# A change to a kernel

A Trainium2 kernel in raw Bass. Each change is traced through the code before it is run; then its result is given, and at the end why.

## The inputs

From the reference program:

~~~python
kernel_name = 'mk_conv_seq_d4_conv_nchw128_r2_a26876'
~~~

The reference program's inputs, by name, type and shape:

~~~text
x: float32 [4, 64, 32, 32]
L0_conv_w1: float32 [64, 64]
L0_conv_b1: float32 [64]
L0_conv_w2: float32 [64, 64]
L0_conv_b2: float32 [64]
L0_conv_w3: float32 [64, 64]
L0_conv_b3: float32 [64]
L0_conv_wd1: float32 [64, 64]
L0_conv_bd1: float32 [64]
L0_conv_wd2: float32 [64, 64]
L0_conv_bd2: float32 [64]
L0_conv_alpha: float32 []
L1_conv_w1: float32 [64, 64, 3, 3]
L1_conv_alpha1: float32 [1]
L1_conv_gamma1: float32 [64]
L1_conv_beta1: float32 [64]
L1_conv_w2: float32 [64, 64, 3, 3]
L1_conv_alpha2: float32 [1]
L1_conv_gamma2: float32 [64]
L1_conv_beta2: float32 [64]
L2_conv_w1: float32 [64, 64, 3, 3]
L2_conv_w2: float32 [64, 64, 3, 3]
L2_conv_gamma1: float32 [64]
L2_conv_beta1: float32 [64]
L2_conv_mean1: float32 [64]
L2_conv_var1: float32 [64]
L2_conv_gamma2: float32 [64]
L2_conv_beta2: float32 [64]
L2_conv_mean2: float32 [64]
L2_conv_var2: float32 [64]
L3_conv_w1: float32 [16, 64]
L3_conv_g1: float32 [16]
L3_conv_b1: float32 [16]
L3_conv_x_min: float32 [16, 4]
L3_conv_x_max: float32 [16, 4]
L3_conv_y_min: float32 [16, 4]
L3_conv_y_max: float32 [16, 4]
L3_conv_g2: float32 [64]
L3_conv_b2: float32 [64]
~~~

## The kernel

This version passes the check below. Parts that the changes do not touch are left out, as marked.

~~~python
from contextlib import ExitStack
import concourse.bass as bass
from concourse import mybir
F32 = mybir.dt.float32
BF16 = mybir.dt.bfloat16
F32R = mybir.dt.float32r
ALU = mybir.AluOpType
ACT = mybir.ActivationFunctionType
AX = mybir.AxisListType
NB, C, H, W = 4, 64, 32, 32
S2 = W // 2
HW = H * W
HALF = H * S2
JT = HW // 128
PITCH = S2 + 1
PAD = 1 + (H + 2) * PITCH + 1
OC, BOX = 16, 4
EPS = 1e-5
MAGIC = 12582912.0
QN, QP = -4.0, 3.0
LEVELS = 15.0
LSQ_G = float((C * C * 9 * QP) ** -0.5)
(P_B1, P_B2, P_B3, P_BD1, P_BD2, P_ALPHA, P_LA, P_L1G, P_L1B, P_L2G, P_L2B, P_L2M, P_L2V, P_G1, P_BT1,
 P_G2, P_BT2, P_XMAX, P_XMIN, P_YMAX, P_YMIN, P_W1) = (
    0, 1, 2, 3, 4, 5, 6, 8, 10, 12, 14, 16, 18, 20, 21, 22, 38, 54, 118, 182, 246, 310)
P_COLS = 326
K_ID, K_AVG2, K_AVG8, K_AVGQ, K_IR, K_IR1, K_JW, K_JW1, K_MASK = 0, 128, 256, 384, 512, 544, 576, 608, 640
K_COLS = 644
WA_COLS = 640
NA, NBW = 384, 192
WARM = 10
RELU_DVE = (0, 8)
D_AFTER = 5
H_BANK, HT_BANK, AVG_BANK = 6, 4, 5
BANKS = ((6, 4, 5, 0), (7, 1, 2, 3))
LAG = 2
def c_after(b):
    return 2
def b_after(b):
    return 1 if b == 0 else 0
def attention_uses():
    uses = [("C", 0), ("B", 0)]
    for b in range(NB):
        for t in range(JT):
            uses.append(("S", b * JT + t))
            if b == 0 and t == 0:
                uses.append(("D", 0))
            if b + 1 < NB and t in (b_after(b), c_after(b), D_AFTER):
                uses.append(({b_after(b): "B", c_after(b): "C", D_AFTER: "D"}[t], b + 1))
    return uses
def build(nc, x, wa, wconv, par, cst, out):
    uses = attention_uses()
    by_act, by_dve = [], []
    for n, (kind, _) in enumerate(uses):
        by_act.append((by_act[-1] if by_act else 0) + (kind != "D"))
        by_dve.append((by_dve[-1] if by_dve else 0) + (kind == "D"))
    act_after = {u: by_act[n] for n, u in enumerate(uses)}
    slot_of = {u: n % 3 for n, u in enumerate(uses)}
    with ExitStack() as ctx:
        def sb(name, shape, dt=F32):
            return ctx.enter_context(nc.sbuf_tensor(name, [128] + shape, dt))
        def sem(name):
            return ctx.enter_context(nc.semaphore(name))
        def sems(name, n):
            return [sem(f"{name}{i}") for i in range(n)]
        parm = sb("parm", [P_COLS])
        consts = sb("consts", [K_COLS])
        ident_bf = sb("ident_bf", [128], BF16)
        wq = sb("wq", [4, 6, 128], F32R)
        img = sb("img", [2, NB, PAD], F32R)
        spin = sb("spin", [512], BF16)
        y1 = sb("y1", [NB, HALF])
        box_t = sb("box_t", [3, C * H])
        rows_w = sb("rows_w", [OC, BOX * H])
# ... lines 75 to 79 left out
        nb2 = sb("nb2", [1])
        bd = sb("bd", [1])
# ... lines 82 to 111 left out
        def sa(name, shape, dt=F32):
            return att.enter_context(nc.sbuf_tensor(name, [128] + shape, dt))
        xd = sa("xd", [NB, HALF])
        b32 = sa("b32", [2, HW])
        c32 = sa("c32", [2, HALF])
        d32 = sa("d32", [2, JT, C])
        dz = sa("dz", [4, C])
        probs = sa("probs", [3, HW])
        nmax = sa("nmax", [NB * JT])
        zsum = sa("zsum", [NB * JT])
        rz = sa("rz", [NB * JT])
        wbc = sa("wbc", [256])
        wdd = sa("wdd", [WA_COLS - 256])
        wds = sa("wds", [128])
        wval = sa("wval", [C])
        b3b = sa("b3b", [128])
        brow = sa("brow", [C])
        att.close()
        cols_blk = sb("cols_blk", [C, NB, W])
        y2 = sb("y2", [NB, HALF])
        y3 = sb("y3", [NB, HALF])
        tmp = sb("tmp", [2, HALF])
        tmpo = sb("tmpo", [2, HALF])
        x15 = sb("x15", [NB, HALF])
        q_in = sb("q_in", [2, HALF], BF16)
        xi = sb("xi", [NB, HALF], BF16)
        hs = sb("hs", [HALF])
        hblk = sb("hblk", [OC, 128])
        edge_buf = [rows_w[:].rearrange("q o n -> q (o n)")] + [box_t[:, i, :] for i in range(3)]
        xf, fo, ts = (box_t[:, i, :].rearrange("q (o n) -> q o n", o=OC) for i in range(3))
        ps = ctx.enter_context(nc.psum_tensor("ps", [128, 8, 512], F32))
        def slot(u):
            n = slot_of[u]
            return ps[:, 2 * n:2 * n + 2, :].rearrange("q a n -> q (a n)")
        y_of = (y1, y2, y3)
        def image(part, b, kh=1, ds=0, q=slice(0, 128)):
            first = 1 + PITCH * kh + ds
            return img[q, part, b, first:first + H * PITCH].rearrange("q (r s) -> q r s", s=PITCH)[:, :, 0:S2]
        def as_rows(t):
            return t.rearrange("q (r s) -> q r s", s=S2)
        x_in = sems("x_in", NB)
        par_in, wa_in, cst_in, wconv_in = (sem(n) for n in ("par_in", "wa_in", "cst_in", "wconv_in"))
        w_sum, w_fold, w_val, biases = (sem(n) for n in ("w_sum", "w_fold", "w_val", "biases"))
        warm_zero, b_first = sem("warm_zero"), sem("b_first")
        wdd_in, edge_sum, edge_clip = sem("wdd_in"), sem("edge_sum"), sem("edge_clip")
        act_step, d_done = sem("act_step"), sem("d_done")
        bc_ready, d_ready, s_ready = sem("bc_ready"), sem("d_ready"), sem("s_ready")
        max_ready, rz_ready, dz_ready, pv_done = sem("max_ready"), sem("rz_ready"), sem("dz_ready"), sem("pv_done")
# ... lines 160 to 179 left out
            "f_stat", "f_avg", "f_sqr", "f_vavg", "f_ve", "f_sqrt", "f_bias", "f_scale", "f_add", "f_out"))
        chain = sem("dve_chain")
        pchain = sem("pool_chain")
        stored, f_out_dve = sem("stored"), sem("f_out_dve")
        warm = spin[:]
        block = ctx.enter_context(nc.Block())
        @block.sync
        def _(sp):
            sp.dma_start(xd[:, 0, :], x[:, 0:HALF]).then_inc(x_in[0], 16)
            sp.dma_start(xd[:, 1, :], x[:, HALF:2 * HALF]).then_inc(x_in[1], 16)
            sp.dma_start(consts[:], cst).then_inc(cst_in, 16)
            for b in range(2, NB):
                sp.dma_start(xd[:, b, :], x[:, b * HALF:(b + 1) * HALF]).then_inc(x_in[b], 16)
            sp.dma_start(wraw[:].rearrange("q k n -> q (k n)"), wconv).then_inc(wconv_in, 16)
            for g in range(4):
                by_dve_relu = sum(o < 4 * (g + 1) for o in RELU_DVE)
                sp.wait_ge(f_out, 4 * (g + 1) - by_dve_relu)
                sp.wait_ge(f_out_dve, by_dve_relu)
                sp.dma_start(out[:, 512 * g:512 * (g + 1)],
                             fo[:, 4 * g:4 * g + 4, :].rearrange("q o n -> q (o n)")).then_inc(stored, 16)
            sp.wait_ge(stored, 64)
        @block.tensor
        def _(pe):
            mm = nc.tensor.matmul
            pe.wait_ge(warm_zero, 1)
            for _ in range(WARM):
                mm(ps[:, 6, :], warm[:, 0:128], warm, start=True, stop=True)
            def wait_slot(n):
                if n >= 3:
                    if uses[n - 3][0] == "D":
                        pe.wait_ge(d_done, by_dve[n - 3])
                    else:
                        pe.wait_ge(act_step, by_act[n - 3])
                        if n == 4:
                            pe.wait_ge(b_first, 1)
            def project(n, kind, b):
                pe.wait_ge(x_in[b], 16)
                wait_slot(n)
                o = slot((kind, b))
                if kind == "C":
                    mm(o[:, 0:HALF], wbc[:, 128:256], xd[:, b, :], start=True, stop=True).then_inc(bc_ready, 1)
                    return
                if kind == "D" and b == 0:
                    pe.wait_ge(w_val, 1)
                if kind == "D":
                    for i in range(JT // 2):
                        for p in range(2):
                            q = slice(64 * p, 64 * p + 64)
                            last = mm(o[:, 512 * p + 64 * i:512 * p + 64 * i + 64],
                                      xd[q, b, 128 * i:128 * i + 128], wval[q, :], start=True, stop=True)
                    last.then_inc(d_ready, 1)
                    return
                for p in range(2):
                    q = slice(64 * p, 64 * p + 64)
                    last = mm(o[:, 512 * p:512 * p + 512], wbc[q, 0:128], xd[q, b, :], start=True, stop=True)
                last.then_inc(bc_ready, 1)
            def scores(n, g):
                b, t = divmod(g, JT)
                if g == 0:
                    pe.wait_ge(act_step, 1)
                    pe.wait_ge(b_first, 1)
                elif g == JT // 2:
                    pe.wait_ge(act_step, 2)
                elif t == 0:
                    pe.wait_ge(act_step, act_after[("B", b)])
                    pe.wait_ge(act_step, act_after[("C", b)])
                wait_slot(n)
                o = slot(("S", g))
                j = slice(128 * t, 128 * t + 128)
                for p in range(2):
                    q = slice(64 * p, 64 * p + 64)
                    last = mm(o[:, 512 * p:512 * p + 512], b32[q, b % 2, j], c32[q, b % 2, :], start=True, stop=True)
                last.then_inc(s_ready, 1)
            def values(g):
                b, t = divmod(g, JT)
                y = ps[:, 6 + b % 2, :]
                if t == 0:
                    if b >= 2:
                        pe.wait_ge(gen[0], b - 1)
                    mm(y, wds[:], xd[:, b, :], start=True, stop=False)
                pe.wait_ge(dz_ready, g + 1)
                for p in range(2):
                    last = mm(y[64 * p:64 * p + 64, :], dz[:, g % 4, :], probs[:, g % 3, 512 * p:512 * p + 512],
                              start=False, stop=t == JT - 1)
                last.then_inc(pv_done, 1)
            pe.wait_ge(wa_in, 16)
            for n, (kind, i) in enumerate(uses):
                if kind == "S":
                    scores(n, i)
                    if i == 0:
                        pe.wait_ge(w_sum, 2)
                        mm(ps[:, 7, 0:64], wdd[0:64, 0:128], wds[0:64, 0:64], start=True, stop=True)
                        mm(ps[:, 7, 64:128], b3b[0:64, :], wds[0:64, 0:64], start=True, stop=True).then_inc(w_fold, 1)
                    if i >= LAG:
                        values(i - LAG)
                else:
                    project(n, kind, i)
            def arrived(k, b, part):
                if k == 3:
                    pe.wait_ge(q_ready, b + 1)
                else:
                    pe.wait_ge((hi_done, lo_done)[part], NB * k + b + 1)
            def main_taps(k, b, part, begin=True):
                arrived(k, b, part)
                for kh in range(3):
                    mm(ps[:, BANKS[k % 2][b], :], wq[:, k, kh, :], image(part, b, kh),
                       start=begin and part == kh == 0, stop=False)
            def side_taps(k, even, odd, begin=False, stop=False):
                n, down = (3, 0) if k < 2 else (2, 1)
                last = (1 if k < 3 else 0, n - 1)
                for part in range(last[0] + 1):
                    for a in range(n):
                        end = stop and (part, a) == last
                        o = mm(ps[:, BANKS[k % 2][odd], :], wq[64:128, k, 3 + a, :],
                               image(part, odd, a + down, -1, slice(64, 128)),
                               start=begin and part == a == 0, stop=end)
                        e = mm(ps[:, BANKS[k % 2][even], :], wq[0:64, k, 3 + a, :],
                               image(part, even, a, 1, slice(0, 64)), start=False, stop=end)
                done = conv_done[k] if stop else sides_done
                o.then_inc(done, 1)
                e.then_inc(done, 1)
            swaps = [0]
            def swap_images():
                swaps[0] += 2
                pe.wait_ge(sides_done, swaps[0])
            def convolve(k, b, begin=True):
                main_taps(k, b, 0, begin)
                main_taps(k, b, 1, begin)
            def convolve_rest(k):
                side_taps(k, 0, 1)
                convolve(k, 2)
                swap_images()
                side_taps(k, 1, 0, stop=True)
                arrived(k, 3, 0)
                arrived(k, 3, 1)
                side_taps(k, 2, 3, begin=True)
                convolve(k, 3, begin=False)
                swap_images()
                side_taps(k, 3, 2, stop=True)
            def keep_busy(n, bank):
                for _ in range(n):
                    mm(ps[:, bank, :], ident_bf[:], spin[:], start=True, stop=True)
            def average(k):
                spare = BANKS[1 - k][3]
                keep_busy(4, spare)
                pe.wait_ge(bn_mv[k], 1)
                mm(ps[:, BANKS[1 - k][0], 0:2], consts[:, K_AVG2:K_AVG2 + 128], mv[:, k, :],
                   start=True, stop=True).then_inc(bn_avg[k], 1)
                keep_busy((9, 15)[k], spare)
            pe.wait_ge(wq_ready[0], 5)
# ... lines 330 to 335 left out
            values(NB * JT - 1)
            pe.wait_ge(act_step, act_after[("S", NB * JT - 1)])
            convolve(0, 1)
            convolve_rest(0)
# ... lines 340 to 357 left out
            def residual(b, s):
                col = xi[:, b, :].rearrange("q (r s) -> q r s", s=S2)[:, :, s]
                pick = ident_bf[:].rearrange("q (p o x) -> q p o x", p=2, x=BOX)
                for x_ in range(BOX):
                    last = mm(ps[32 * x_:32 * x_ + 32, BANKS[1][b], 32 * s:32 * s + 32], col, pick[:, :, :, x_],
                              start=True, stop=True)
                return last
            def bottleneck(b):
                pe.wait_ge(xi_ready, b + 1)
                for i in range(3):
                    last = mm(ps[32 * b:32 * b + 32, H_BANK, :], wp[:, i, :], xi[:, b, :], start=i == 0, stop=i == 2)
                return last
            def residuals(b, h):
                for s in range(8 * h, 8 * h + 8):
                    last = residual(b, s)
                last.then_inc(xt_ready, 1)
# ... lines 374 to 387 left out
            pe.wait_ge(h_mv, 1)
            mm(ps[:, AVG_BANK, 0:2], consts[:, K_AVG8:K_AVG8 + 128], hmv[:], start=True, stop=True).then_inc(h_avg, 1)
            keep_busy(3, BANKS[0][3])
            pe.wait_ge(h_var, 1)
            mm(ps[:, HT_BANK, 0:1], consts[:, K_AVG8:K_AVG8 + 128], h_v[:], start=True, stop=True).then_inc(h_vavg, 1)
            residuals(2, 0)
            residuals(2, 1)
# ... lines 395 to 407 left out
            def box_rows(g):
                pe.wait_ge(xf_ready, g + 1)
                for o in range(4 * g, 4 * g + 4):
                    last = mm(ps[:, BANKS[1][g], 128 * (o % 4):128 * (o % 4) + 128], hblk[:, o, :], rows_w[:, o, :],
                              start=True, stop=True)
                last.then_inc(t_ready, 1)
            def box_columns(g):
                pe.wait_ge(ts_act, g + 1)
                for o in range(4 * g, 4 * g + 4):
                    for x_ in range(BOX):
                        last = mm(ps[32 * x_:32 * x_ + 32, BANKS[0][g], 128 * (o % 4):128 * (o % 4) + 128],
                                  ts[:, o, 32 * x_:32 * x_ + 32],
                                  cols_blk[:, BOX * o + x_].rearrange("q b j -> q (b j)"), start=True, stop=True)
                last.then_inc(f_ready, 1)
            box_rows(0)
# ... lines 423 to 430 left out
            avg, means, variances = consts[:, K_AVGQ:K_AVGQ + 128], ps[:, BANKS[1][0], 0:OC], ps[:, BANKS[1][1], 0:OC]
            mm(means, avg, st2[:, :, 1], start=True, stop=False)
            mm(means, avg, st2[:, :, 4], start=False, stop=True).then_inc(f_avg, 1)
            mm(variances, avg, st2[:, :, 2], start=True, stop=False)
            mm(variances, avg, st2[:, :, 5], start=False, stop=False)
            pe.wait_ge(f_sqr, 1)
            mm(variances, avg, f_sq[:, :, 0], start=False, stop=False)
            mm(variances, avg, f_sq[:, :, 1], start=False, stop=True).then_inc(f_vavg, 1)
        @block.scalar
        def _(act):
            act.dma_start(wbc[:], wa[:, 0:256]).then_inc(wa_in, 16)
            act.dma_start(parm[:], par).then_inc(par_in, 16)
            act.dma_start(wdd[:], wa[:, 256:WA_COLS]).then_inc(wdd_in, 16)
            def run(o, i, f, **kw):
                return nc.scalar.activation(o, i, f, **kw)
            def b_out(b):
                act.wait_ge(bc_ready, 2 * b + 1)
                run(b32[:, b % 2, :], slot(("B", b)), ACT.Identity, bias=parm[:, P_B1:P_B1 + 1]).then_inc(act_step, 1)
            def c_out(b):
                act.wait_ge(bc_ready, 2 * b + 2)
                run(c32[:, b % 2, :], slot(("C", b))[:, 0:HALF], ACT.Identity, bias=nb2[:], scale=-1.0)\
                    .then_inc(act_step, 1)
            def exponentials(g):
                act.wait_ge(max_ready, g + 1)
                if g >= 3:
                    act.wait_ge(pv_done, g - 2)
                run(probs[:, g % 3, :], slot(("S", g)), ACT.Exp, bias=nmax[:, g:g + 1], scale=-1.0,
                    accum_out=zsum[:, g:g + 1]).then_inc(act_step, 1)
            def image_out(k, b, src, func, **kw):
                run(image(0, b), as_rows(src), func, **kw).then_inc(hi_done, 1)
                run(y_of[k][:, b, :], src, func, **kw).then_inc(gen[k], 1)
            def block0_out(b):
                act.wait_ge(pv_done, JT * (b + 1))
                image_out(0, b, ps[:, 6 + b % 2, :], ACT.Identity, bias=bd[:])
            act.wait_ge(warm_zero, 1)
            run(zsum[:, 0:1], warm[:, 0:1], ACT.Exp)
            act.wait_ge(par_in, 16)
            act.wait_ge(biases, 2)
            act.wait_ge(bc_ready, 1)
            run(c32[:, 0, :], slot(("C", 0))[:, 0:HALF], ACT.Identity, bias=nb2[:], scale=-1.0).then_inc(act_step, 1)
            act.wait_ge(bc_ready, 2)
            run(b32[:, 0, HALF:HW], slot(("B", 0))[:, HALF:HW], ACT.Identity, bias=parm[:, P_B1:P_B1 + 1])\
                .then_inc(act_step, 1)
            for kind, i in uses:
                if kind != "S":
                    continue
                b, t = divmod(i, JT)
                exponentials(i)
                if b + 1 < NB:
                    if t == b_after(b):
                        b_out(b + 1)
                    if t == c_after(b):
                        c_out(b + 1)
                if t == 4 and b >= 1:
                    block0_out(b - 1)
                if i == NB * JT - 3:
                    act.wait_ge(wconv_in, 16)
                    run(wraw[:, 2:4, 0:512], wraw[:, 2:4, 0:512], ACT.Tanh).then_inc(tanh_done, 1)
            block0_out(NB - 1)
            act.wait_ge(ev_var, 1)
            run(ev_rstd[:], ev_var_r[:], ACT.Sqrt).then_inc(ev_sqrt, 1)
            act.wait_ge(bn_var[0], 1)
            run(bn_rstd[:, 0:1], bn_recip[:, 0:1], ACT.Sqrt).then_inc(bn_sqrt[0], 1)
            act.wait_ge(bn_ready[0], 2)
            for b in range(NB):
                image_out(1, b, ps[:, BANKS[0][b], :], ACT.Relu, bias=bn_b[:, 0:1], scale=bn_a[:, 0:1])
            act.wait_ge(cols_ready, 1)
            for b in range(NB):
                run(cols_blk[:, :, b, :], box_t[:, 2, :].rearrange("q (k j) -> q k j", j=W), ACT.Copy,
                    scale=consts[:, K_MASK + b:K_MASK + b + 1]).then_inc(cols_placed, 1)
            act.wait_ge(bn_var[1], 1)
            run(bn_rstd[:, 1:2], bn_recip[:, 1:2], ACT.Sqrt).then_inc(bn_sqrt[1], 1)
            act.wait_ge(bn_ready[1], 2)
            act.wait_ge(ev_ready, 1)
            def inner(b):
                act.wait_ge(conv_done[2], b + 1)
                if b < 2:
                    act.wait_ge(gen[2], b + 3)
                else:
                    act.wait_ge(q_ready, b - 1)
                run(tmp[:, b % 2, :], ps[:, BANKS[0][b], :], ACT.Relu, bias=ev_bias[:, 0:1], scale=ev_scale[:, 0:1])\
                    .then_inc(q_relu, 1)
            def outer_out(b):
                act.wait_ge(sum_ready, b + 1)
                image_out(2, b, tmp[:, b % 2, :], ACT.Relu, bias=bn_b[:, 1:2])
            def scaled(b):
                act.wait_ge(gen[2], b + 1)
                run(x15[:, b, :], y3[:, b, :], ACT.Identity, bias=ev_bias[:, 1:2], scale=LEVELS)\
                    .then_inc(x15_ready, 1)
# ... lines 520 to 531 left out
            def x_out(b):
                act.wait_ge(xt_ready, 2 * (b + 1))
                run(xf[:, :, 32 * b:32 * b + 32], ps[:, BANKS[1][b], :].rearrange("q (j o) -> q o j", o=OC), ACT.Copy,
                    scale=1.0 / LEVELS).then_inc(xf_ready, 1)
            def rows_out(g):
                act.wait_ge(t_ready, g + 1)
                run(ts[:, 4 * g:4 * g + 4, :].rearrange("q o n -> q (o n)"), ps[:, BANKS[1][g], :], ACT.Copy)\
                    .then_inc(ts_act, 1)
            x_out(0)
            x_out(1)
            act.wait_ge(h_ve, 1)
            run(h_rstd[:], h_recip[:], ACT.Sqrt).then_inc(h_sqrt, 1)
            act.wait_ge(h_ab, 2)
            run(hs[:].rearrange("q (s r) -> q r s", r=H), ps[:, H_BANK, :].rearrange("q (r s) -> q r s", s=S2),
                ACT.Relu, bias=h_b[:], scale=h_a[:]).then_inc(h_ready, 1)
            x_out(2)
            act.wait_ge(hblk_zero, 1)
            act.wait_ge(tr_ready, 1)
            for q in range(2):
                rows = slice(32 * q, 32 * q + 32)
                run(hblk[rows, :, rows], ps[rows, HT_BANK, :].rearrange("q (m o) -> q o m", o=OC), ACT.Copy)\
                    .then_inc(hblk_act, 1)
            x_out(3)
            for g in range(4):
                rows_out(g)
            act.wait_ge(f_ve, 1)
            run(f_rstd[:], f_recip[:], ACT.Sqrt).then_inc(f_sqrt, 1)
            act.wait_ge(f_bias, 1)
            for o in range(OC):
                if o not in RELU_DVE:
                    act.wait_ge(f_add, o + 1)
                    run(fo[:, o, :], fo[:, o, :], ACT.Relu, bias=f_b[:, o:o + 1]).then_inc(f_out, 1)
        @block.vector
        def _(dve):
            V = nc.vector
            links = [0]
            def link(ins):
                links[0] += 1
                ins.then_inc(chain, 1)
                dve.wait_ge(chain, links[0])
            V.memset(warm, 0.0).then_inc(warm_zero, 1)
            images = img[:].rearrange("q i b n -> q (i b) n").bitcast(F32)
            V.memset(images[:, :, 0:1 + PITCH], 0.0).then_inc(borders_zero, 1)
            V.memset(images[:, :, PAD - 1 - PITCH:PAD], 0.0).then_inc(borders_zero, 1)
            V.memset(images[:, :, 2 * PITCH:2 * PITCH + H * PITCH].rearrange("q i (r s) -> q i r s", s=PITCH)[:, :, :, 0], 0.0)\
                .then_inc(borders_zero, 1)
            dve.wait_ge(par_in, 16)
            V.tensor_scalar(nb2[:], parm[:, P_B2:P_B2 + 1], -1.0, None, ALU.mult).then_inc(biases, 1)
            V.tensor_tensor(bd[:], parm[:, P_BD1:P_BD1 + 1], parm[:, P_BD2:P_BD2 + 1], ALU.add).then_inc(biases, 1)
            V.tensor_copy(b3b[:], parm[:, P_B3:P_B3 + 1].to_broadcast([128, 128])).then_inc(w_sum, 1)
            def first_half_of_b():
                dve.wait_ge(bc_ready, 2)
                V.tensor_scalar(b32[:, 0, 0:HALF], slot(("B", 0))[:, 0:HALF], parm[:, P_B1:P_B1 + 1], None, ALU.add)\
                    .then_inc(b_first, 1)
            def value_weights():
                dve.wait_ge(w_fold, 1)
                alpha = parm[:, P_ALPHA:P_ALPHA + 1]
                V.tensor_scalar(wval[:], ps[:, 7, 0:64], alpha, None, ALU.mult).then_inc(w_val, 1)
                link(V.tensor_scalar(brow[:], ps[:, 7, 64:128], alpha, None, ALU.mult))
            def d_out(b):
                dve.wait_ge(d_ready, b + 1)
                if b >= 2:
                    dve.wait_ge(dz_ready, JT * (b - 1))
                both = slot(("D", b)).rearrange("q (p n) -> q p n", p=2)[:, :, 0:256]
                V.tensor_tensor(d32[:, b % 2].rearrange("q (p t) c -> q p t c", p=2),
                                both.rearrange("q p (t c) -> q p t c", c=C),
                                brow[:].unsqueeze(1).unsqueeze(1).to_broadcast([128, 2, JT // 2, C]), ALU.add)\
                    .then_inc(d_done, 1)
            def normalise(g):
                b, t = divmod(g, JT)
                dve.wait_ge(act_step, act_after[("S", g)])
                V.reciprocal(rz[:, g:g + 1], zsum[:, g:g + 1]).then_inc(rz_ready, 1)
                dve.wait_ge(rz_ready, g + 1)
                if t == 0:
                    dve.wait_ge(d_done, b + 1)
                if g >= 4:
                    dve.wait_ge(pv_done, g - 3)
                V.tensor_scalar(dz[:, g % 4, :], d32[:, b % 2, t, :], rz[:, g:g + 1], None, ALU.mult)\
                    .then_inc(dz_ready, 1)
            def low_part(k, b):
                dve.wait_ge(hi_done, NB * k + b + 1)
                dve.wait_ge(gen[k], b + 1)
                V.tensor_tensor(image(1, b), as_rows(y_of[k][:, b, :]), image(0, b).bitcast(F32), ALU.subtract)\
                    .then_inc(lo_done, 1)
            def place_b(k, src, nbw):
                for half in range(2):
                    q = slice(64 * half, 64 * half + 64)
                    o = slice(64 * (1 - half), 64 * (1 - half) + 64)
                    yield wq[q, k, 3:3 + nbw, o], src[q, NA:NA + 64 * nbw].rearrange("q (a n) -> q a n", n=64)
            def lsq_scales():
                la = parm[:, P_LA:P_LA + 2]
                link(V.tensor_scalar(lsq_t[:], la, LSQ_G, None, ALU.mult))
                link(V.tensor_tensor(lsq[:], la, lsq_t[:], ALU.subtract))
                link(V.tensor_tensor(lsq[:], lsq_t[:], lsq[:], ALU.add))
                link(V.reciprocal(lsq_r[:], lsq[:]))
                link(V.tensor_tensor(lsq_sq[:], lsq[:], lsq[:], ALU.mult))
                link(V.tensor_tensor(lsq_gain[:], lsq[:], parm[:, P_L1G:P_L1G + 2], ALU.mult))
                link(V.tensor_scalar(ev_add[:], parm[:, P_L2V:P_L2V + 2], EPS, None, ALU.add))
                V.reciprocal(ev_var_r[:], ev_add[:]).then_inc(ev_var, 1)
            def lsq_round(k):
                dve.wait_ge(wconv_in, 16)
                dve.wait_ge(wq_zero, 1)
                w = wtmp[:, k, :]
                link(V.tensor_scalar(w, wraw[:, k, :], lsq_r[:, k:k + 1], QP, ALU.mult, ALU.min))
                link(V.tensor_scalar(w, w, QN, MAGIC, ALU.max, ALU.add))
                V.tensor_scalar(wq[:, k, 0:3, :], w[:, 0:NA].rearrange("q (a n) -> q a n", n=128), MAGIC, None,
                                ALU.subtract).then_inc(wq_ready[k], 3)
            def lsq_side(k):
                for o, i in place_b(k, wtmp[:, k, :], 3):
                    V.tensor_scalar(o, i, MAGIC, None, ALU.subtract).then_inc(wq_ready[k], 1)
            def tanh_max():
                dve.wait_ge(tanh_done, 1)
                V.tensor_reduce(wmax[:], wraw[:, 2:4, 0:NA], AX.X, ALU.max, apply_absolute_value=True)\
                    .then_inc(wmax_part, 1)
            def tanh_scale():
                dve.wait_ge(wmax_done, 1)
                link(V.tensor_scalar(wden[:], wmax_all[:], 2.0, None, ALU.mult))
                link(V.reciprocal(wden[:], wden[:]))
            def tanh_weights(k):
                n = NA + 128
                w = wtmp[:, k - 2, 0:n]
                dve.wait_ge(wq_ready[k - 2], 5)
                link(V.tensor_scalar(w, wraw[:, k, 0:n], wden[:, k - 2:k - 1], 0.5, ALU.mult, ALU.add))
                link(V.tensor_scalar(w, w, LEVELS, MAGIC, ALU.mult, ALU.add))
                V.tensor_scalar(wq[:, k, 0:3, :], w[:, 0:NA].rearrange("q (a n) -> q a n", n=128), MAGIC,
                                LEVELS / 2, ALU.subtract, ALU.subtract).then_inc(wq_ready[k], 3)
                for o, i in place_b(k, w, 2):
                    V.tensor_scalar(o, i, MAGIC, LEVELS / 2, ALU.subtract, ALU.subtract).then_inc(wq_ready[k], 1)
                dve.wait_ge(wq_ready[k], 5)
                V.memset(wq[0:64, k, 0, 64:128].bitcast(F32), 0.0).then_inc(wq_ready[k], 1)
                V.memset(wq[64:128, k, 2, 0:64].bitcast(F32), 0.0).then_inc(wq_ready[k], 1)
            def clip_edges(i):
                v = edge_buf[i]
                dve.wait_ge(edge_sum, i + 1)
                V.tensor_scalar(v, v, 0.0, 1.0, ALU.max, ALU.min).then_inc(edge_clip, 1)
            dve.wait_ge(wdd_in, 16)
            V.tensor_tensor(wds[:], wdd[:, 128:256], wdd[:, 256:384], ALU.add).then_inc(w_sum, 1)
            first_half_of_b()
            value_weights()
            for kind, i in uses:
                if kind == "D":
                    d_out(i)
                if kind != "S":
                    continue
                b, t = divmod(i, JT)
                dve.wait_ge(s_ready, i + 1)
                V.tensor_reduce(nmax[:, i:i + 1], slot(("S", i)), AX.X, ALU.min).then_inc(max_ready, 1)
                if i >= 1:
                    normalise(i - 1)
                if b >= 1:
                    if t == 6:
                        low_part(0, b - 1)
                if i == 8:
                    lsq_scales()
                if i == 16:
                    lsq_round(0)
                if i == 16:
# ... lines 689 to 700 left out
            def normalisation(k):
                c = slice(k, k + 1)
                avg = ps[:, BANKS[1 - k][0], 0:2]
                V.bn_aggr(mv[:, k, :], st[:, k].rearrange("q b n -> q (b n)")).then_inc(bn_mv[k], 1)
                dve.wait_ge(bn_avg[k], 1)
                dve.wait_ge(bn_mv[k], 1)
                link(V.tensor_tensor(bn_dev[:, c], mv[:, k, 0:1], avg[:, 0:1], ALU.subtract))
                link(V.scalar_tensor_tensor(bn_v[:, c], bn_dev[:, c], bn_dev[:, c], avg[:, 1:2], ALU.mult, ALU.add))
                link(V.tensor_scalar(bn_v[:, c], bn_v[:, c], lsq_sq[:, c], EPS, ALU.mult, ALU.add))
                V.reciprocal(bn_recip[:, c], bn_v[:, c]).then_inc(bn_var[k], 1)
# ... lines 711 to 713 left out
                V.scalar_tensor_tensor(bn_b[:, c], bn_mg[:, c], bn_rstd[:, c], parm[:, P_L1B + k:P_L1B + k + 1],
                                       ALU.mult, ALU.add).then_inc(bn_ready[k], 1)
                dve.wait_ge(bn_ready[k], 2)
            def inner_normalisation():
                eg, eb, em = (parm[:, p:p + 2] for p in (P_L2G, P_L2B, P_L2M))
                dve.wait_ge(ev_sqrt, 1)
                link(V.tensor_tensor(ev_gain[:], ev_rstd[:], eg, ALU.mult))
                link(V.tensor_tensor(ev_shift[:], em, ev_gain[:], ALU.mult))
                link(V.tensor_tensor(ev_add[:], eb, ev_shift[:], ALU.subtract))
                link(V.tensor_scalar(ev_bias[:], ev_add[:], LEVELS, None, ALU.mult))
                link(V.tensor_scalar(ev_scale[:, 0:1], ev_gain[:, 0:1], 2.0, None, ALU.mult))
                V.tensor_scalar(ev_scale[:, 1:2], ev_gain[:, 1:2], 2.0 / LEVELS, None, ALU.mult).then_inc(ev_ready, 1)
                dve.wait_ge(ev_ready, 1)
            def link_stats(k, b):
                dve.wait_ge(conv_done[k], b + 1)
                link(V.bn_stats(st[:, k, b, :], ps[:, BANKS[k][b], :]))
# ... lines 730 to 742 left out
            def add_residual(b):
                if b >= 2:
                    dve.wait_ge(gen[2], b - 1)
                V.scalar_tensor_tensor(tmp[:, b % 2, :], ps[:, BANKS[1][b], :], bn_a[:, 1:2], y1[:, b, :],
                                       ALU.mult, ALU.add).then_inc(sum_ready, 1)
            def round_inner(b):
                v = tmp[:, b % 2, :]
                dve.wait_ge(q_relu, b + 1)
                V.tensor_scalar(q_in[:, b % 2, :], v, MAGIC, MAGIC, ALU.add, ALU.subtract).then_inc(q_int, 1)
                dve.wait_ge(q_int, b + 1)
                V.tensor_scalar(image(0, b), as_rows(q_in[:, b % 2, :]), LEVELS, None, ALU.min).then_inc(q_ready, 1)
            def outer(b):
                v = tmpo[:, b % 2, :]
                dve.wait_ge(conv_done[3], b + 1)
                dve.wait_ge(x15_ready, b + 1)
                link(V.scalar_tensor_tensor(v, ps[:, BANKS[1][b], :], ev_scale[:, 1:2], x15[:, b, :],
                                            ALU.mult, ALU.add))
                link(V.tensor_scalar(xi[:, b, :], v, MAGIC, MAGIC, ALU.add, ALU.subtract))
                V.tensor_scalar(xi[:, b, :], xi[:, b, :], 0.0, LEVELS, ALU.max, ALU.min).then_inc(xi_ready, 1)
# ... lines 762 to 782 left out
            link(V.tensor_tensor(h_dev[:], hmv[:, 0:1], ps[:, AVG_BANK, 0:1], ALU.subtract))
            V.scalar_tensor_tensor(h_v[:], h_dev[:], h_dev[:], hmv[:, 1:2], ALU.mult, ALU.add).then_inc(h_var, 1)
            link(V.tensor_scalar(h_gain[:], parm[:, P_G1:P_G1 + 1], 1.0 / LEVELS, None, ALU.mult))
            link(V.scalar_tensor_tensor(h_mg[:], ps[:, AVG_BANK, 0:1], -1.0, h_gain[:], ALU.mult, ALU.mult))
# ... lines 787 to 814 left out
            dve.wait_ge(f_sqrt, 1)
            V.tensor_tensor(f_a[:], f_rstd[:], parm[:, P_G2:P_G2 + OC], ALU.mult).then_inc(f_scale, 1)
            V.tensor_tensor(f_mgr[:], f_mg[:], f_rstd[:], ALU.mult).then_inc(f_scale, 1)
            dve.wait_ge(f_scale, 2)
            dve.wait_ge(xf_ready, NB)
            for o in range(OC):
                V.scalar_tensor_tensor(fo[:, o, :], ps[:, BANKS[0][o // 4], 128 * (o % 4):128 * (o % 4) + 128],
                                       f_a[:, o:o + 1], xf[:, o, :], ALU.mult, ALU.add).then_inc(f_add, 1)
                if o == 0:
                    V.tensor_tensor(f_b[:], f_mgr[:], parm[:, P_BT2:P_BT2 + OC], ALU.add).then_inc(f_bias, 1)
                if o - 1 in RELU_DVE:
                    dve.wait_ge(f_bias, 1)
# ... lines 827 to 830 left out
        def _(pool):
            G = nc.gpsimd
            links = [0]
            def link(ins):
                links[0] += 1
                ins.then_inc(pchain, 1)
                pool.wait_ge(pchain, links[0])
            G.memset(wq[:].bitcast(F32), 0.0).then_inc(wq_zero, 1)
            pool.wait_ge(wq_zero, 1)
            pool.wait_ge(cst_in, 16)
            G.tensor_copy(ident_bf[:], consts[:, K_ID:K_ID + 128]).then_inc(id_ready, 1)
            pool.wait_ge(id_ready, 1)
            def edge(i, offset, table):
                G.tensor_tensor(edge_buf[i].rearrange("q (k j) -> q k j", j=W),
                                parm[:, offset:offset + C].unsqueeze(2).to_broadcast([128, C, W]),
                                consts[:, table:table + W].unsqueeze(1).to_broadcast([128, C, W]), ALU.add)\
                    .then_inc(edge_sum, 1)
                pool.wait_ge(edge_sum, i + 1)
            pool.wait_ge(par_in, 16)
            w1 = parm[:, P_W1:P_W1 + OC]
            link(G.memset(wp[:], 0.0))
            link(G.tensor_copy(w1p[:, 0, :], w1))
            link(G.tensor_tensor(w1f[:], w1, w1p[:, 0, :], ALU.subtract))
            link(G.tensor_copy(w1p[:, 1, :], w1f[:]))
            link(G.tensor_tensor(w1p[:, 2, :], w1f[:], w1p[:, 1, :], ALU.subtract))
            link(G.tensor_copy(wp[0:64, :, 0:OC], w1p[0:64]))
            G.tensor_copy(wp[64:128, :, OC:2 * OC], w1p[64:128]).then_inc(wp_ready, 1)
            pool.wait_ge(wp_ready, 1)
            edge(0, P_XMAX, K_IR1)
            edge(1, P_XMIN, K_IR)
            edge(2, P_YMAX, K_JW1)
            edge(3, P_YMIN, K_JW)
            pool.wait_ge(wmax_part, 1)
            G.partition_all_reduce(wmax_all[:], wmax[:], 128, bass.bass_isa.ReduceOp.max).then_inc(wmax_done, 1)
            pool.wait_ge(wmax_done, 1)
            pool.wait_ge(edge_clip, 2)
            G.tensor_tensor(edge_buf[0], edge_buf[0], edge_buf[1], ALU.subtract).then_inc(rows_ready, 1)
            pool.wait_ge(rows_ready, 1)
            pool.wait_ge(edge_clip, 4)
            G.tensor_tensor(edge_buf[3], edge_buf[2], edge_buf[3], ALU.subtract).then_inc(cols_ready, 1)
            pool.wait_ge(cols_ready, 1)
            pool.wait_ge(pv_done, NB * JT)
            G.memset(hblk[:], 0.0).then_inc(hblk_zero, 1)
            pool.wait_ge(hblk_zero, 1)
def constants():
    import numpy as np
    k = np.zeros((128, K_COLS), np.float32)
    q = np.arange(128)
    k[:, K_ID:K_ID + 128] = np.eye(128)
    k[:, K_AVG2:K_AVG2 + 128] = (q[:, None] % 64 == q[None] % 64) / 2
    k[:, K_AVG8:K_AVG8 + 128] = (q[:, None] % 16 == q[None] % 16) / 8
    k[:, K_AVGQ:K_AVGQ + 128] = (q[:, None] // 32 == q[None] // 32) / 64
    n = np.arange(32)
    r = q % 32
    w = 8 * (q // 8 % 4) + 2 * (q // 32) + q % 2
    k[:, K_IR:K_IR + 32] = n - r[:, None]
    k[:, K_IR1:K_IR1 + 32] = n - r[:, None] + 1
    k[:, K_JW:K_JW + 32] = n - w[:, None]
    k[:, K_JW1:K_JW1 + 32] = n - w[:, None] + 1
    k[:, K_MASK:K_MASK + 4] = (q[:, None] // 2 % 4) == np.arange(4)
    return k
def kernel(**inputs):
    import numpy as np
    import concourse.bacc as bacc
    from concourse.bass_utils import run_bass_kernel_spmd
    a = {n: np.asarray(v) for n, v in inputs.items()}
    x = a["x"].reshape(NB, C, H, S2, 2).transpose(4, 1, 0, 2, 3).reshape(2 * C, NB * HALF)
    def twice(m, axis=0):
        return np.concatenate([m, m], axis=axis)
    l0 = {n: a["L0_conv_" + n] for n in ("w1", "w2", "w3", "wd1", "wd2")}
    def diagonal(m):
        z = np.zeros_like(m)
        return np.concatenate([np.concatenate([m, z], axis=1), np.concatenate([z, m], axis=1)])
    wa = np.concatenate([twice(twice(l0["w1"].T), 1), diagonal(l0["w2"].T), twice(twice(l0["w3"]), 1),
                         diagonal(l0["wd1"].T), diagonal(l0["wd2"].T)], axis=1)
    def taps(w, picks):
        t = w.transpose(1, 2, 3, 0)
        return np.concatenate([np.concatenate([t[:, kh, kw, :] for kh, kw in picks[p]], axis=1) for p in range(2)])
    col = {(0, 0): 1, (1, 0): 2, (0, 1): 0, (1, 1): 1}
    main = [[(kh, col[i, o]) for kh in range(3) for o in range(2)] for i in range(2)]
    side1 = [[(kh, 2) for kh in range(3)], [(kh, 0) for kh in range(3)]]
    side2 = [[(0, 2), (1, 2), (2, 2)], [(1, 0), (2, 0), (0, 0)]]
    wconv = np.concatenate([taps(a[n], [m + s for m, s in zip(main, side)]) for n, side in (
        ("L1_conv_w1", side1), ("L1_conv_w2", side1), ("L2_conv_w1", side2), ("L2_conv_w2", side2))], axis=1)
    def column(v, n=1):
        return np.tile(np.ravel(v), n)[:, None]
    def everywhere(v):
        return np.broadcast_to(np.ravel(v)[None], (128, np.size(v)))
    cols = [column(a["L0_conv_" + n], 2) for n in ("b1", "b2", "b3", "bd1", "bd2")]
    cols += [column(a[n], 128) for n in ("L0_conv_alpha", "L1_conv_alpha1", "L1_conv_alpha2")]
    cols += [column(a["L1_conv_" + n], 2) for n in ("gamma1", "gamma2", "beta1", "beta2")]
    cols += [column(a["L2_conv_" + n], 2) for n in (
        "gamma1", "gamma2", "beta1", "beta2", "mean1", "mean2", "var1", "var2")]
    cols += [column(a["L3_conv_" + n], 8) for n in ("g1", "b1")]
    cols += [np.repeat(a["L3_conv_" + n].reshape(OC, BOX).T, 32, axis=0) for n in ("g2", "b2")]
    cols += [everywhere(a["L3_conv_" + n]) for n in ("x_max", "x_min", "y_max", "y_min")]
    cols.append(twice(a["L3_conv_w1"].T))
    par = np.concatenate(cols, axis=1)
    sent = {"x": x, "wa": wa, "wconv": wconv, "par": par, "cst": constants()}
    sent = {n: np.ascontiguousarray(v) for n, v in sent.items()}
    nc = bacc.Bacc("TRN2", target_bir_lowering=False, num_devices=1)
    args = [nc.dram_tensor(n, v.shape, mybir.dt.from_np(v.dtype), kind="ExternalInput").ap() for n, v in sent.items()]
    args.append(nc.dram_tensor("out", (128, OC * 128), F32, kind="ExternalOutput").ap())
    build(nc, *args)
    r = run_bass_kernel_spmd(nc, [sent], core_ids=[0])
    got = r.results[0]["out"].reshape(BOX, H, OC, NB, W)
    return np.ascontiguousarray(got.transpose(3, 2, 0, 1, 4)).reshape(NB, C, H, W)
~~~

## The check

Each version is built for the chip and then run in the instruction-level simulator with its race detector on. The run must end, and the outputs must be finite and agree with the reference within bounds. A version can fail by a data race, a semaphore race, a deadlock, NaN or inf, wrong values, a read of memory that it has not written, or a refusal by the build. The simulator fills memory that was never written with NaN and refuses most reads of bytes that still belong to an earlier tile.

## Change 1, to the kernel above

~~~diff
--- before.py
+++ after.py
@@ -26,9 +26,10 @@
 P_COLS = 326
 K_ID, K_AVG2, K_AVG8, K_AVGQ, K_IR, K_IR1, K_JW, K_JW1, K_MASK = 0, 128, 256, 384, 512, 544, 576, 608, 640
 K_COLS = 644
-WA_COLS = 640
+HEAD = 6
+WA_COLS = 640 + HEAD
 NA, NBW = 384, 192
-WARM = 10
+WARM = 7
 RELU_DVE = (0, 8)
 D_AFTER = 5
 H_BANK, HT_BANK, AVG_BANK = 6, 4, 5
@@ -43,7 +44,7 @@
     for b in range(NB):
         for t in range(JT):
             uses.append(("S", b * JT + t))
-            if b == 0 and t == 0:
+            if b == 0 and t == 1:
                 uses.append(("D", 0))
             if b + 1 < NB and t in (b_after(b), c_after(b), D_AFTER):
                 uses.append(({b_after(b): "B", c_after(b): "C", D_AFTER: "D"}[t], b + 1))
@@ -120,8 +121,8 @@
         nmax = sa("nmax", [NB * JT])
         zsum = sa("zsum", [NB * JT])
         rz = sa("rz", [NB * JT])
-        wbc = sa("wbc", [256])
-        wdd = sa("wdd", [WA_COLS - 256])
+        wbc = sa("wbc", [256 + HEAD])
+        wdd = sa("wdd", [WA_COLS - 256 - HEAD])
         wds = sa("wds", [128])
         wval = sa("wval", [C])
         b3b = sa("b3b", [128])
@@ -147,6 +148,8 @@
         def image(part, b, kh=1, ds=0, q=slice(0, 128)):
             first = 1 + PITCH * kh + ds
             return img[q, part, b, first:first + H * PITCH].rearrange("q (r s) -> q r s", s=PITCH)[:, :, 0:S2]
+        def head(p):
+            return wbc[:, 256 + p:257 + p]
         def as_rows(t):
             return t.rearrange("q (r s) -> q r s", s=S2)
         x_in = sems("x_in", NB)
@@ -186,7 +189,10 @@
         @block.sync
         def _(sp):
             sp.dma_start(xd[:, 0, :], x[:, 0:HALF]).then_inc(x_in[0], 16)
+            sp.wait_ge(wa_in, 16)
+            sp.dma_start(wdd[:], wa[:, 256 + HEAD:WA_COLS]).then_inc(wdd_in, 16)
             sp.dma_start(xd[:, 1, :], x[:, HALF:2 * HALF]).then_inc(x_in[1], 16)
+            sp.dma_start(parm[:], par).then_inc(par_in, 16)
             sp.dma_start(consts[:], cst).then_inc(cst_in, 16)
             for b in range(2, NB):
                 sp.dma_start(xd[:, b, :], x[:, b * HALF:(b + 1) * HALF]).then_inc(x_in[b], 16)
@@ -202,8 +208,10 @@
         def _(pe):
             mm = nc.tensor.matmul
             pe.wait_ge(warm_zero, 1)
-            for _ in range(WARM):
-                mm(ps[:, 6, :], warm[:, 0:128], warm, start=True, stop=True)
+            def keep_warm(n):
+                for _ in range(n):
+                    mm(ps[:, 6, :], warm[:, 0:128], warm, start=True, stop=True)
+            keep_warm(WARM)
             def wait_slot(n):
                 if n >= 3:
                     if uses[n - 3][0] == "D":
@@ -211,7 +219,7 @@
                     else:
                         pe.wait_ge(act_step, by_act[n - 3])
                         if n == 4:
-                            pe.wait_ge(b_first, 1)
+                            pe.wait_ge(b_first, 2)
             def project(n, kind, b):
                 pe.wait_ge(x_in[b], 16)
                 wait_slot(n)
@@ -236,11 +244,13 @@
             def scores(n, g):
                 b, t = divmod(g, JT)
                 if g == 0:
+                    keep_warm(3)
                     pe.wait_ge(act_step, 1)
-                    pe.wait_ge(b_first, 1)
+                if g in (0, 1):
+                    pe.wait_ge(b_first, g + 1)
                 elif g == JT // 2:
                     pe.wait_ge(act_step, 2)
-                elif t == 0:
+                elif g > 0 and t == 0:
                     pe.wait_ge(act_step, act_after[("B", b)])
                     pe.wait_ge(act_step, act_after[("C", b)])
                 wait_slot(n)
@@ -266,7 +276,7 @@
             for n, (kind, i) in enumerate(uses):
                 if kind == "S":
                     scores(n, i)
-                    if i == 0:
+                    if i == 1:
                         pe.wait_ge(w_sum, 2)
                         mm(ps[:, 7, 0:64], wdd[0:64, 0:128], wds[0:64, 0:64], start=True, stop=True)
                         mm(ps[:, 7, 64:128], b3b[0:64, :], wds[0:64, 0:64], start=True, stop=True).then_inc(w_fold, 1)
@@ -438,14 +448,12 @@
             mm(variances, avg, f_sq[:, :, 1], start=False, stop=True).then_inc(f_vavg, 1)
         @block.scalar
         def _(act):
-            act.dma_start(wbc[:], wa[:, 0:256]).then_inc(wa_in, 16)
-            act.dma_start(parm[:], par).then_inc(par_in, 16)
-            act.dma_start(wdd[:], wa[:, 256:WA_COLS]).then_inc(wdd_in, 16)
+            act.dma_start(wbc[:], wa[:, 0:256 + HEAD]).then_inc(wa_in, 16)
             def run(o, i, f, **kw):
                 return nc.scalar.activation(o, i, f, **kw)
             def b_out(b):
                 act.wait_ge(bc_ready, 2 * b + 1)
-                run(b32[:, b % 2, :], slot(("B", b)), ACT.Identity, bias=parm[:, P_B1:P_B1 + 1]).then_inc(act_step, 1)
+                run(b32[:, b % 2, :], slot(("B", b)), ACT.Identity, bias=head(P_B1)).then_inc(act_step, 1)
             def c_out(b):
                 act.wait_ge(bc_ready, 2 * b + 2)
                 run(c32[:, b % 2, :], slot(("C", b))[:, 0:HALF], ACT.Identity, bias=nb2[:], scale=-1.0)\
@@ -464,12 +472,11 @@
                 image_out(0, b, ps[:, 6 + b % 2, :], ACT.Identity, bias=bd[:])
             act.wait_ge(warm_zero, 1)
             run(zsum[:, 0:1], warm[:, 0:1], ACT.Exp)
-            act.wait_ge(par_in, 16)
             act.wait_ge(biases, 2)
             act.wait_ge(bc_ready, 1)
             run(c32[:, 0, :], slot(("C", 0))[:, 0:HALF], ACT.Identity, bias=nb2[:], scale=-1.0).then_inc(act_step, 1)
             act.wait_ge(bc_ready, 2)
-            run(b32[:, 0, HALF:HW], slot(("B", 0))[:, HALF:HW], ACT.Identity, bias=parm[:, P_B1:P_B1 + 1])\
+            run(b32[:, 0, HALF:HW], slot(("B", 0))[:, HALF:HW], ACT.Identity, bias=head(P_B1))\
                 .then_inc(act_step, 1)
             for kind, i in uses:
                 if kind != "S":
@@ -575,17 +582,18 @@
             V.memset(images[:, :, PAD - 1 - PITCH:PAD], 0.0).then_inc(borders_zero, 1)
             V.memset(images[:, :, 2 * PITCH:2 * PITCH + H * PITCH].rearrange("q i (r s) -> q i r s", s=PITCH)[:, :, :, 0], 0.0)\
                 .then_inc(borders_zero, 1)
-            dve.wait_ge(par_in, 16)
-            V.tensor_scalar(nb2[:], parm[:, P_B2:P_B2 + 1], -1.0, None, ALU.mult).then_inc(biases, 1)
-            V.tensor_tensor(bd[:], parm[:, P_BD1:P_BD1 + 1], parm[:, P_BD2:P_BD2 + 1], ALU.add).then_inc(biases, 1)
-            V.tensor_copy(b3b[:], parm[:, P_B3:P_B3 + 1].to_broadcast([128, 128])).then_inc(w_sum, 1)
+            dve.wait_ge(wa_in, 16)
+            V.tensor_scalar(nb2[:], head(P_B2), -1.0, None, ALU.mult).then_inc(biases, 1)
+            V.tensor_tensor(bd[:], head(P_BD1), head(P_BD2), ALU.add).then_inc(biases, 1)
+            V.tensor_copy(b3b[:], head(P_B3).to_broadcast([128, 128])).then_inc(w_sum, 1)
             def first_half_of_b():
                 dve.wait_ge(bc_ready, 2)
-                V.tensor_scalar(b32[:, 0, 0:HALF], slot(("B", 0))[:, 0:HALF], parm[:, P_B1:P_B1 + 1], None, ALU.add)\
-                    .then_inc(b_first, 1)
+                for cols in (slice(0, 128), slice(128, HALF)):
+                    V.tensor_scalar(b32[:, 0, cols], slot(("B", 0))[:, cols], head(P_B1), None, ALU.add)\
+                        .then_inc(b_first, 1)
             def value_weights():
                 dve.wait_ge(w_fold, 1)
-                alpha = parm[:, P_ALPHA:P_ALPHA + 1]
+                alpha = head(P_ALPHA)
                 V.tensor_scalar(wval[:], ps[:, 7, 0:64], alpha, None, ALU.mult).then_inc(w_val, 1)
                 link(V.tensor_scalar(brow[:], ps[:, 7, 64:128], alpha, None, ALU.mult))
             def d_out(b):
@@ -664,9 +672,10 @@
                 v = edge_buf[i]
                 dve.wait_ge(edge_sum, i + 1)
                 V.tensor_scalar(v, v, 0.0, 1.0, ALU.max, ALU.min).then_inc(edge_clip, 1)
+            first_half_of_b()
             dve.wait_ge(wdd_in, 16)
             V.tensor_tensor(wds[:], wdd[:, 128:256], wdd[:, 256:384], ALU.add).then_inc(w_sum, 1)
-            first_half_of_b()
+            dve.wait_ge(par_in, 16)
             value_weights()
             for kind, i in uses:
                 if kind == "D":
@@ -901,8 +910,12 @@
     def diagonal(m):
         z = np.zeros_like(m)
         return np.concatenate([np.concatenate([m, z], axis=1), np.concatenate([z, m], axis=1)])
-    wa = np.concatenate([twice(twice(l0["w1"].T), 1), diagonal(l0["w2"].T), twice(twice(l0["w3"]), 1),
-                         diagonal(l0["wd1"].T), diagonal(l0["wd2"].T)], axis=1)
+    def column(v, n=1):
+        return np.tile(np.ravel(v), n)[:, None]
+    head = [column(a["L0_conv_" + n], 2) for n in ("b1", "b2", "b3", "bd1", "bd2")]
+    head.append(column(a["L0_conv_alpha"], 128))
+    wa = np.concatenate([twice(twice(l0["w1"].T), 1), diagonal(l0["w2"].T)] + head + [
+        twice(twice(l0["w3"]), 1), diagonal(l0["wd1"].T), diagonal(l0["wd2"].T)], axis=1)
     def taps(w, picks):
         t = w.transpose(1, 2, 3, 0)
         return np.concatenate([np.concatenate([t[:, kh, kw, :] for kh, kw in picks[p]], axis=1) for p in range(2)])
@@ -912,8 +925,6 @@
     side2 = [[(0, 2), (1, 2), (2, 2)], [(1, 0), (2, 0), (0, 0)]]
     wconv = np.concatenate([taps(a[n], [m + s for m, s in zip(main, side)]) for n, side in (
         ("L1_conv_w1", side1), ("L1_conv_w2", side1), ("L2_conv_w1", side2), ("L2_conv_w2", side2))], axis=1)
-    def column(v, n=1):
-        return np.tile(np.ravel(v), n)[:, None]
     def everywhere(v):
         return np.broadcast_to(np.ravel(v)[None], (128, np.size(v)))
     cols = [column(a["L0_conv_" + n], 2) for n in ("b1", "b2", "b3", "bd1", "bd2")]
~~~

### Trace

**Step 1. The hunks, in order.**
- Constants: `HEAD = 6`, `WA_COLS` 640 to 646, `WARM` 10 to 7.
- `attention_uses`: the use `("D", 0)` moves from after S0 to after S1. This touches slot numbers, `by_act`, `by_dve`, and every loop over `uses`.
- `wbc` grows to 262 columns; `wdd` becomes 646-256-6 = 384, as before.
- `head(p)` names column 256+p of `wbc`.
- SP queue: waits `wa_in`, then loads `wdd`; loads `parm` after `xd[:, 1]`.
- PE: `keep_warm(n)` on bank 6; `wait_slot` asks `b_first` 2 at n == 4.
- `scores`: three warm matmuls at g == 0, `b_first` g+1 for g 0 and 1, `elif` chain adjusted.
- The fold matmuls into bank 7 move from i == 0 to i == 1.
- ACT queue: only the `wbc` load is left; biases come from `head`; `par_in` wait removed.
- DVE: waits `wa_in` in place of `par_in`; `nb2`, `bd`, `b3b`, alpha from `head`; first half of B in two instructions; that work moves ahead of the `wds` sum; `par_in` waited before `value_weights`.
- Host: six head columns placed into `wa`; `column` defined earlier.

**Step 2. Head columns and layout.** Does `head(P_ALPHA)` stay inside `wbc`? P_ALPHA is 5, so column 261 of 262. The host order is 128 + 128 + (b1, b2, b3, bd1, bd2, alpha) + 128 + 128 + 128 = 646, and P_B1..P_ALPHA are 0..5 in that order. The load `wa[:, 0:256 + HEAD]` covers 262 and `wa[:, 256 + HEAD:WA_COLS]` gives 384. Each name finds its bytes.

**Step 3. Who orders reads of `wbc` and `parm`?** DVE reads `head` after `dve.wait_ge(wa_in, 16)`. ACT reads it after `act.wait_ge(biases, 2)`, and the biases follow that DVE wait. PE has `pe.wait_ge(wa_in, 16)`. For `parm`, DVE waits `par_in` before `value_weights`, ahead of `lsq_scales`; the pool keeps its own wait. The later ACT biases printed read `bd`, `bn_b` and the like rather than `parm`. SP's wait on `wa_in` depends on an ACT-issued DMA that waits for nothing. All close.

**Step 4. The new order of uses.** With `b_after(0)` = 1 and `c_after` = 2: n0 C0, n1 B0, n2 S0, n3 S1, n4 D0, n5 B1, n6 S2, n7 C1. Slots n % 3: C0 banks 0-1, B0 banks 2-3, S0 banks 4-5, S1 banks 0-1, D0 banks 2-3, B1 banks 4-5, S2 banks 0-1, C1 banks 2-3.
`by_act`: 1, 2, 3, 4, 4, 5, 6, 7. ACT's order is C0, B0, exp 0, exp 1, `b_out(1)`, exp 2, `c_out(1)`, which gives the same counts.

**Step 5. Can PE overwrite a slot still being read?** At n = 3, S1 waits `act_step` 1, so C0 has been evacuated. At n = 4, D0 waits `act_step` 2 and `b_first` 2, so both readers of B0 are finished. At n = 5, B1 waits `act_step` 3; exp 0 itself follows `max_ready` 1, so the DVE minimum over S0 is over too. At n = 7, C1 waits `d_done` 1. Every reuse is guarded.

**Step 6. Split of B0.** S0 reads `b32` columns 0:128 after `b_first` 1; S1 reads 128:256 after `b_first` 2; S2 and S3 come later on PE. S4 (g == JT // 2) takes `act_step` 2 for the other half, still reached since g = 4 is not in (0, 1). ACT reads bank 3 and DVE bank 2 of B0, so no shared bank. The Trainium skill's PSUM page states that two engines on one bank and quadrant collide, and different banks do not.

**Step 7. Warm matmuls and the fold.** `keep_warm(3)` writes bank 6 before any `values`; no other engine touches bank 6 yet. The fold into bank 7 follows S1 and waits `w_sum` 2: one increment from `b3b`, one from `wds`, both before any DVE wait on `w_fold`. PE does not need a DVE reduction before the fold. So `value_weights` proceeds and `w_val` arrives. D0 on PE then waits `w_val` 1 and runs, giving `d_ready` 1.

**Step 8. The DVE loop by hand.** Does every loop over `uses` tolerate D0 behind S1? The DVE loop runs `d_out(i)` when it meets a "D" entry, and for "S" does the minimum and then `if i >= 1: normalise(i - 1)`.
- S0: waits `s_ready` 1, writes `nmax` 0, `max_ready` 1; i = 0, so no `normalise`.
- S1: waits `s_ready` 2, writes `nmax` 1, `max_ready` 2; then `normalise(0)`. It waits `act_step` at `act_after[("S", 0)]` = 3, which exp 0 gives. It forms `rz` 0 and waits `rz_ready` 1. Then t == 0, so `dve.wait_ge(d_done, b + 1)` asks `d_done` >= 1.
- D0: `d_out(0)`, whose `.then_inc(d_done, 1)` would give the first count, is the next entry.

The wait stands in front of its own increment on the same in-order instruction stream. In the earlier order S0, D0, S1, `d_out(0)` preceded `normalise(0)`. No hunk touches `normalise` or the loop.

**Step 9. Can `d_done` come from elsewhere?** The printed code increments it only in `d_out`. `by_dve` counts exactly one per "D" use, and PE and DVE otherwise only wait on it. The omitted loop lines sit after the `normalise` call, so they cannot run before this wait. DVE stays blocked for ever.

**Step 10. What the others do.** ACT completes exp 1 on `max_ready` 2. PE issues B1 (n = 5), S2 (n = 6, `act_step` 4), then `values(0)` waits `dz_ready` 1, which only `normalise(0)` gives. ACT performs `b_out(1)` and then waits `max_ready` 3. SP waits `f_out`. Nothing can release DVE.

**Step 11. Other places.** Later D uses keep their order: D1 follows S5, well ahead of `normalise(8)` at i = 9. The new DVE and ACT operands are `[128, 1]` SBUF scalars or a broadcast of one, and a pointer scalar of that form is legal by the VectorE page.

**Step 12. Weighing.** Slots, banks, head columns and loads close. The one fault is certain on every schedule: DVE waits for `d_done` 1 before it issues the only instruction that raises it. No race or bad read is found ahead of it, so the forecast is a hang early in the attention phase.

Verdict before the run: it deadlocks (chance of passing: 3 in 100).

### Result

The version deadlocked.

~~~text
DeadlockException: Deadlock detected!
simulate(): machine quiescent with 31 timeline(s) still parked — deadlock:
  core 0 I-1093: parked on SemWait { wait: SyncWait { sync_type: semaphore, id: 122, ant_name: Some("max_ready"), wait_mode: sem_ge_imm, wait_value: Some(3), wait_reg: None }, receive_overhead_ns: 8 }
  core 0 I-125: parked on SemWait { wait: SyncWait { sync_type: semaphore, id: 124, ant_name: Some("dz_ready"), wait_mode: sem_ge_imm, wait_value: Some(1), wait_reg: None }, receive_overhead_ns: 29 }
  core 0 I-1342: parked on SemWait { wait: SyncWait { sync_type: semaphore, id: 118, ant_name: Some("d_done"), wait_mode: sem_ge_imm, wait_value: Some(1), wait_reg: None }, receive_overhead_ns: 7 }
[cut]
~~~

## Trying a fix

Step 8 found it, and step 10 the other waiters: `d_done` 1 is DVE in `normalise(0)`, `dz_ready` 1 is PE in `values(0)`, `max_ready` 3 is ACT in `exponentials(2)`. The message is cut. `normalise(0)` has to follow `d_out(0)`; the moved use can stay.

~~~diff
--- before.py
+++ after.py
@@ -681,4 +681,6 @@
                 if kind == "D":
                     d_out(i)
+                    if i == 0:
+                        normalise(0)
                 if kind != "S":
                     continue
@@ -686,5 +688,5 @@
                 dve.wait_ge(s_ready, i + 1)
                 V.tensor_reduce(nmax[:, i:i + 1], slot(("S", i)), AX.X, ALU.min).then_inc(max_ready, 1)
-                if i >= 1:
+                if i >= 2:
                     normalise(i - 1)
                 if b >= 1:
~~~

DVE now runs both minima, `d_out(0)`, `normalise(0)`, and at S2 `normalise(1)`. D0 on PE needs only `act_step` 2, `b_first` 2 and `w_val` 1, all raised earlier, so no new cycle forms. Each `normalise` still runs once and in order, so the `dz_ready` counts hold. The hang hid everything after it: the shifted `wbc` layout and left-out lines are the remaining risk, and it looks small. Chance of passing: 90 in 100.

The patched version passed the check.

The pass confirms that the hang is gone and that nothing behind it fails in the simulator; no chip ran it. This cures the fault: `normalise(0)` reads what `d_out(0)` writes, so no order is added beyond that need, and D0 keeps its new place. The forecast's "needs only" is false: `project` also has `pe.wait_ge(x_in[b], 16)`, and the fold ahead of D0 waits for `w_sum` 2. "Each `normalise` still runs once" rests on left-out lines: the printed loop calls it only up to `normalise(30)`. The pass bears out the last call, since `values(NB * JT - 1)` waits for `dz_ready` 32. No hunk was tested alone.

## Why change 1 failed

The deciding rule comes from the code: a wait may not precede its sole producer on one in-order queue. Before the change the order S0, D0, S1 in `uses` put `d_out(0)` ahead of the lagging `normalise(0)`; nothing else protected that wait. The Trainium skill's TensorE page gives VectorE a strict FIFO, so a chip would hang too (not run).

The trace in hindsight. The forecast of a deadlock was right. Step 8 decided it, and Step 9 closed the escape by finding no other increment of `d_done` in the printed code. Its reason about the omitted loop lines is false: they stand after the `normalise` call in the loop body, but the pass for S0 goes through that part of the body before S1 calls `normalise(0)`. The conclusion holds all the same, since the run ended with a wait for `d_done` 1 unmet. Step 10 predicted the two other parked waits that the cut message shows. The pass of the patched version supports Steps 2 to 7 in the simulator: slots, split B0 and loads gave no error there.

To carry over. When an entry moves in a list that several engines loop over, replay each engine's loop and check that no wait it issues comes before an increment that its count needs, on that same queue or through a ring of waits over several queues, including waits hidden in a lagging helper such as `normalise(i - 1)`.
